# A change to a kernel

A Trainium2 kernel in raw Bass. Each change is traced through the code before it is run; then its result is given, and at the end why.

## The inputs

From the reference program:

~~~python
kernel_name = 'mk_flamingo_gated_d1_seqx_r4_7b5037'
~~~

The reference program's inputs, by name, type and shape:

~~~text
x: float32 [8, 512, 256]
ctx_1024: float32 [8, 512, 256]
g_xattn: float32 [1]
g_ffn: float32 [1]
L0_ffn_qweights: int32 [6, 256, 256]
L0_ffn_scales: float32 [6, 256, 16]
L0_ffn_biases: float32 [6, 256]
L0_ffn_lora_a: float32 [6, 32, 256]
L0_ffn_lora_b: float32 [6, 256, 32]
L0_ffn_ln_gamma: float32 [3, 256]
L0_ffn_ln_beta: float32 [3, 256]
~~~

## The kernel

This version passes the check below.

~~~python
from contextlib import ExitStack
import numpy as np
import concourse.bass as bass
from concourse import mybir
from concourse.alu_op_type import AluOpType as ALU
F32 = mybir.dt.float32
BF16 = mybir.dt.bfloat16
I32 = mybir.dt.int32
F32R = mybir.dt.float32r
ACT = mybir.ActivationFunctionType
B, S, D = 8, 512, 256
HEADS, HD = 16, 16
P = 128
T = S // P
NF = D // P
C = 64
NC = P // C
HH = HEADS // NF
SLOTS = 2
PAIRS = B // SLOTS
UNITS = SLOTS * T
PAIR_W = 2 * HD
BLOCKS = 3
LORA_ROWS = 3
LAYERS = 2 * BLOCKS
RANK = 32
GROUP = 16
QUERY_TILES = 4
BIAS_ROWS = 65
LN_EPS = 1e-5
LN_PASSES = BLOCKS + 1
C_ID, C_DIAG, C_PICK, C_CAUSAL, C_END = 0, P, 2 * P, 3 * P, 3 * P + C
def build(nc, x_d, ctx_d, gates_d, q_d, scale_d, bias_d, la_d, lbt_d, vec_d, const_d, tab_d, out_d):
    es = ExitStack()
    with es:
        def sb(name, shape, dt=F32):
            return es.enter_context(nc.sbuf_tensor(name, shape, dt))
        def before(name, shape):
            with nc.sbuf_tensor(name, shape, F32) as t:
                return t
        def sem(name):
            return es.enter_context(nc.semaphore(name))
        def per_slot(name):
            return [sem(f"{name}{s}") for s in range(SLOTS)]
        const = sb("const", [P, C_END])
        ident = const[:, C_ID:C_ID + P]
        diag16 = const[:, C_DIAG:C_DIAG + P]
        pick = const[:, C_PICK:C_PICK + P].rearrange("p (c n) -> p c n", c=NC)
        causal = const[:, C_CAUSAL:C_CAUSAL + C]
        tab = sb("tab", [P, T, 4, D])
        vec = sb("vec", [P, 3, BLOCKS, NF])
        gate = sb("gate", [P, 2])
        tanh_gate = sb("tanh_gate", [P, 2])
        minus_half = sb("minus_half", [P, T])
        w1 = sb("w1", [P, BLOCKS, NF, D])
        w2_hi = sb("w2_hi", [P, BLOCKS, NF, D], F32R)
        w2 = before("w2", [P, BLOCKS, NF, D])
        w2_lo = sb("w2_lo", [P, BLOCKS, NF, D], F32R)
        def weight(l):
            return w1[:, l // 2] if l % 2 == 0 else w2[:, l // 2]
        ones = sb("ones", [P, P], BF16)
        bias_rows = sb("bias_rows", [P, BLOCKS, D], BF16)
        x = sb("x", [P, SLOTS, T, D])
        ctx = sb("ctx", [P, SLOTS, T, D])
        v_chunk = sb("v_chunk", [P, SLOTS, T, HEADS, NC, HD])
        qr = sb("qr", [P, QUERY_TILES, D])
        kr = sb("kr", [P, SLOTS, T, D])
        q_prod = sb("q_prod", [P, 2, 2, D])
        k_prod = sb("k_prod", [P, 2, 2, D])
        qT = sb("qT", [P, SLOTS, NF, S])
        kT = sb("kT", [P, SLOTS, NF, S])
        q_wide = sb("q_wide", [P, SLOTS, NF, HH, S])
        u_exact = sb("u_exact", [P, NF, S])
        bias_h = u_exact[0:BIAS_ROWS].rearrange("p f n -> p (f n)")[:, 0:BLOCKS * D // 2].bitcast(BF16).rearrange(
            "p (b d) -> p b d", b=BLOCKS)
        intra = u_exact[:, 0].rearrange("p (b g n) -> p b g n", b=2, g=HEADS // 4)
        xstat = sb("xstat", [P, SLOTS, T, 6])
        xsum, minus_mean, xdiff = sb("xsum", [P, SLOTS, T]), sb("minus_mean", [P, SLOTS, T]), sb("xdiff", [P, SLOTS, T])
        xm2, xd2 = sb("xm2", [P, SLOTS, T]), sb("xd2", [P, SLOTS, T])
        xve = sb("xve", [P, SLOTS, T])
        row_gate = sb("row_gate", [P, SLOTS, T])
        xrs = sb("xrs", [P, SLOTS, T])
        st = sb("st", [P, SLOTS, 2, 2, 6])
        mv = sb("mv", [P, SLOTS, 2, 2, 2])
        ve = sb("ve", [P, SLOTS, 2, 2])
        nm = sb("nm", [P, SLOTS, 2, 2])
        nm2 = sb("nm2", [P, SLOTS, 2, 2])
        rs = sb("rs", [P, SLOTS, 2, 2])
        nb = sb("nb", [P, SLOTS, 2, 2])
        x1 = sb("x1", [P, SLOTS, T, D])
        zn = sb("zn", [P, SLOTS, T, D])
        shared = before("shared", [P, 4 * NF * S])
        state = shared[:, 0:2 * NF * S].rearrange("p (s r f n) -> p s r f n", s=SLOTS, r=4, f=NF)
        sT = shared[:, 2 * NF * S:3 * NF * S].rearrange("p (b h n) -> p b h n", b=2, h=HH)
        u_hi, u_lo = sb("u_hi", [P, NF, S], F32R), sb("u_lo", [P, NF, S], F32R)
        hT = [sb(f"h{s}", [P, NF, S]) for s in range(SLOTS - 1, -1, -1)][::-1]
        q_int = x1[:, :, :, :].rearrange("p s t d -> p (s t) d").bitcast(I32)
        q_int2 = zn[:, 0, :, :].bitcast(I32)
        bias_f = zn[0:BIAS_ROWS, 1, 0:BLOCKS, :]
        w_scale = shared[:, 0:NF * LAYERS * D].rearrange("p (k o) -> p k o", k=NF)
        la = shared[:, LAYERS * NF * D:(LAYERS * NF + 2) * D].rearrange("p (j o) -> p j o", j=2)
        lbt = shared[:, (LAYERS * NF + 2) * D:(LAYERS * NF + 4) * D].rearrange("p (j o) -> p j o", j=2)
        bank = [es.enter_context(nc.psum_tensor(f"bank{i}", [P, 512], F32)) for i in range(8)]
        const_in, vec_in, gate_in = sem("const_in"), sem("vec_in"), sem("gate_in")
        tab_in = [sem(f"tab_in{i}") for i in range(T // 2)]
        q_in, scale_in, lora_in, bias_in = sem("q_in"), sem("scale_in"), sem("lora_in"), sem("bias_in")
        x_in, ctx_in, wide_in = per_slot("x_in"), per_slot("ctx_in"), per_slot("wide_in")
        zn_moved = sem("zn_moved")
        v_zero, v_ready, wide_zero, ones_set, half_set = sem("v_zero"), sem("v_ready"), sem("wide_zero"), sem("ones_set"), sem("half_set")
        gate_tanh = sem("gate_tanh")
        bias_rounded, bias_rest, bias_set = sem("bias_rounded"), sem("bias_rest"), sem("bias_set")
        w_deq, w_scaled, lora_ps, w_ready = sem("w_deq"), sem("w_scaled"), sem("lora_ps"), sem("w_ready")
        x_stat, x_sum, x_mean, x_var = sem("x_stat"), sem("x_sum"), sem("x_mean"), sem("x_var")
        x_ve, x_rs, rg_ready = sem("x_ve"), sem("x_rs"), sem("rg_ready")
        q_mul, q_ready, k_mul, k_ready = sem("q_mul"), sem("q_ready"), sem("k_mul"), sem("k_ready")
        q_centred = sem("q_centred")
        t_ps, t_ev = sem("t_ps"), sem("t_ev")
        score_ps, score_ev = sem("score_ps"), sem("score_ev")
        state_ps, state_ev = sem("state_ps"), sem("state_ev")
        intra_ps, intra_ev = sem("intra_ps"), sem("intra_ev")
        tok_ps, x1_ready = sem("tok_ps"), sem("x1_ready")
        ln_st, ln_mv, ln_ve, ln_rs, ln_nb = sem("ln_st"), sem("ln_mv"), sem("ln_ve"), sem("ln_rs"), sem("ln_nb")
        zn_ready = sem("zn_ready")
        h_ps, h_ev_act, h_ev_dve = sem("h_ps"), sem("h_ev_act"), sem("h_ev_dve")
        y1_ps, z_ps, y2_ps, h_res = sem("y1_ps"), sem("z_ps"), sem("y2_ps"), sem("h_res")
        u_gelu = sem("u_gelu")
        u_lo_ready = [sem(f"u_lo_ready{f}") for f in range(NF)]
        w2_round, w2_rest = sem("w2_round"), sem("w2_rest")
        o_ps, o_ev = sem("o_ps"), sem("o_ev")
        x_v = x_d.rearrange("b (t p) d -> b p t d", p=P)
        ctx_v = ctx_d.rearrange("b (t p) d -> b p t d", p=P)
        out_v = out_d.rearrange("b (t p) d -> b p t d", p=P)
        def ln_event(k, s, d):
            return (k * SLOTS + s) * 2 + d
        LN_EVENTS = LN_PASSES * SLOTS * 2
        block = es.enter_context(nc.Block())
        @block.sync
        def _(sp):
            def load_x(p, s):
                sp.dma_start(x[:, s], x_v[SLOTS * p + s]).then_inc(x_in[s], 16)
            def load_ctx(p, s):
                sp.dma_start(ctx[:, s], ctx_v[SLOTS * p + s]).then_inc(ctx_in[s], 16)
            def load_tables(i):
                sp.dma_start(tab[:, 2 * i:2 * i + 2], tab_d[:, 2 * i:2 * i + 2]).then_inc(tab_in[i], 16)
            def spread_queries(p, s):
                sp.wait_ge(t_ev, 2 * UNITS * p + 2 * T * (s + 1))
                for h in range(HH):
                    rows = slice(h * HD, (h + 1) * HD)
                    sp.dma_start(q_wide[rows, s, :, h, :], qT[rows, s]).then_inc(wide_in[s], 16)
            def pair(p, more):
                if more:
                    for s in range(SLOTS):
                        sp.wait_ge(x1_ready, UNITS * p + T * (s + 1))
                        load_x(p + 1, s)
                        load_ctx(p + 1, s)
                    for s in range(SLOTS):
                        spread_queries(p + 1, s)
                for s in range(SLOTS):
                    sp.wait_ge(o_ev, 2 * SLOTS * p + 2 * (s + 1))
                    sp.dma_start(out_v[SLOTS * p + s], zn[:, s]).then_inc(zn_moved, 16)
            load_x(0, 0)
            load_tables(0)
            load_ctx(0, 0)
            load_tables(1)
            load_x(0, 1)
            load_ctx(0, 1)
            sp.dma_start(q_int, q_d[:, 0:8, :]).then_inc(q_in, 16)
            sp.dma_start(q_int2, q_d[:, 8:12, :]).then_inc(zn_moved, 16)
            groups = P // GROUP
            for k in range(NF):
                sp.dma_start(w_scale[:, k, :],
                             scale_d[k * groups:(k + 1) * groups].unsqueeze(1).broadcast_to([groups, GROUP, LAYERS * D])
                             ).then_inc(scale_in, 16)
            for s in range(SLOTS):
                sp.wait_ge(wide_zero, s + 1)
                spread_queries(0, s)
            with sp.Fori(0, PAIRS - 1) as p:
                pair(p, True)
            pair(PAIRS - 1, False)
            sp.wait_ge(zn_moved, 16 + 16 * SLOTS * PAIRS)
        @block.gpsimd
        def _(pool):
            def prepare_k(p, s, t):
                n = UNITS * p + T * s + t
                pool.wait_ge(ctx_in[s], 16 * p + 16)
                pool.tensor_tensor(k_prod[:, t % 2], ctx[:, s, t, :].unsqueeze(1).broadcast_to([P, 2, D]),
                                   tab[:, t, 2:4, :], ALU.mult).then_inc(k_mul, 1)
                pool.wait_ge(k_mul, n + 1)
                pairs = k_prod[:, t % 2].rearrange("p a (i r) -> p a i r", r=2)
                pool.tensor_tensor(kr[:, s, t, :].rearrange("p (i r) -> p i r", r=2), pairs[:, 0],
                                   pairs[:, 1, :, ::-1], ALU.add).then_inc(k_ready, 1)
            def prepare_q(p, s, t):
                n = UNITS * p + T * s + t
                u = T * s + t
                centred = qr[:, u % QUERY_TILES, :]
                pool.wait_ge(q_centred, n - UNITS + 1)
                pool.tensor_tensor(q_prod[:, t % 2], centred.unsqueeze(1).broadcast_to([P, 2, D]),
                                   tab[:, t, 0:2, :], ALU.mult).then_inc(q_mul, 1)
                pool.wait_ge(q_mul, n + 1)
                pairs = q_prod[:, t % 2].rearrange("p a (i r) -> p a i r", r=2)
                pool.tensor_tensor(centred.rearrange("p (i r) -> p i r", r=2), pairs[:, 0],
                                   pairs[:, 1, :, ::-1], ALU.add).then_inc(q_ready, 1)
            def gate_rows(p, s):
                pool.wait_ge(x_ve, SLOTS * p + s + 1)
                pool.tensor_tensor(xrs[:, s, :], xve[:, s, :], minus_half[:, :], ALU.pow).then_inc(x_rs, 1)
                pool.wait_ge(x_rs, SLOTS * p + s + 1)
                pool.tensor_tensor(row_gate[:, s, :], xrs[:, s, :], tanh_gate[:, 0:1].broadcast_to([P, T]),
                                   ALU.mult).then_inc(rg_ready, 1)
            def inverse_std(p, e):
                s, d = e // 2 % SLOTS, e % 2
                n = LN_EVENTS * p + e
                pool.wait_ge(ln_ve, 2 * n + 2)
                pool.tensor_tensor(rs[:, s, d], ve[:, s, d], minus_half[:, 0:2], ALU.pow).then_inc(ln_rs, 1)
                pool.wait_ge(ln_rs, n + 1)
                pool.tensor_tensor(nb[:, s, d], nm[:, s, d], rs[:, s, d], ALU.mult).then_inc(ln_nb, 1)
            def u_rest(p, blk, s):
                n = (BLOCKS * p + blk) * SLOTS + s
                pool.wait_ge(u_gelu, 2 * NF * n + 4)
                pool.tensor_tensor(u_lo[:, 1], u_exact[:, 1], u_hi[:, 1].bitcast(F32),
                                   ALU.subtract).then_inc(u_lo_ready[1], 1)
            def pair(p, more):
                for d in range(2):
                    inverse_std(p, ln_event(0, 0, d))
                for t in range(T - 1) if more else []:
                    prepare_k(p + 1, 0, t)
                for d in range(2):
                    inverse_std(p, ln_event(0, 1, d))
                    if more and d == 0:
                        prepare_k(p + 1, 0, T - 1)
                for blk in range(BLOCKS):
                    for s in range(SLOTS):
                        inverse_std(p, ln_event(blk + 1, s, 0))
                        if s == 1:
                            u_rest(p, blk, 0)
                        elif blk >= 1:
                            u_rest(p, blk - 1, 1)
                        inverse_std(p, ln_event(blk + 1, s, 1))
                        what, slot, t0 = ((prepare_q, 0, 0), (prepare_q, 0, 2), (prepare_k, 1, 0), (prepare_q, 1, 0),
                                          (prepare_k, 1, 2), (prepare_q, 1, 2))[SLOTS * blk + s]
                        for t in (t0, t0 + 1) if more else ():
                            what(p + 1, slot, t)
                for s in range(SLOTS) if more else []:
                    gate_rows(p + 1, s)
            pool.memset(minus_half[:, :], -0.5).then_inc(half_set, 1)
            pool.memset(ones[:, :], 1.0).then_inc(ones_set, 1)
            pool.memset(q_wide[:, 0].rearrange("p f h s -> p (f h s)"), 0.0).then_inc(wide_zero, 1)
            for s in range(SLOTS):
                for t in range(T):
                    pool.wait_ge(tab_in[t // 2], 16)
                    prepare_k(0, s, t)
                    if s == 1 and t % 2 == 1:
                        pool.wait_ge(bias_set, t // 2 + 2)
                        pool.tensor_tensor(bias_f, bias_f, bias_h[:, :, :], ALU.subtract).then_inc(bias_rest, 1)
            pool.wait_ge(half_set, 1)
            pool.wait_ge(gate_tanh, 1)
            for s in range(SLOTS):
                gate_rows(0, s)
            pool.memset(q_wide[:, 1].rearrange("p f h s -> p (f h s)"), 0.0).then_inc(wide_zero, 1)
            for b in range(BLOCKS):
                pool.wait_ge(w2_round, b + 1)
                pool.tensor_tensor(w2_lo[:, b], w2[:, b], w2_hi[:, b].bitcast(F32), ALU.subtract).then_inc(w2_rest, 1)
            with pool.Fori(0, PAIRS - 1) as p:
                pair(p, True)
            pair(PAIRS - 1, False)
        @block.scalar
        def _(act):
            act.dma_start(const[:, :], const_d).then_inc(const_in, 16)
            act.dma_start(bias_f, bias_d.partition_broadcast(BIAS_ROWS)).then_inc(bias_in, 16)
            act.dma_start(la[0:LORA_ROWS * RANK], la_d).then_inc(lora_in, 16)
            act.dma_start(lbt[0:LORA_ROWS * RANK], lbt_d).then_inc(lora_in, 16)
            act.dma_start(gate[:, :], gates_d.partition_broadcast(P)).then_inc(gate_in, 16)
            act.dma_start(vec[:, :, :, :], vec_d).then_inc(vec_in, 16)
            def normalise(p, e, src):
                s, d = e // 2 % SLOTS, e % 2
                act.wait_ge(ln_nb, LN_EVENTS * p + e + 1)
                for i in range(2):
                    act.activation(zn[:, s, 2 * d + i, :], src(s, d, i), ACT.Identity,
                                   bias=nb[:, s, d, i:i + 1], scale=rs[:, s, d, i:i + 1]).then_inc(zn_ready, 1)
            def from_x1(s, d, i):
                return x1[:, s, 2 * d + i, :]
            def from_y1(s, d, i):
                return bank[2 * s + d][:, i * D:(i + 1) * D]
            def evacuate_intra(p, u):
                act.wait_ge(intra_ps, 2 * UNITS * p + 2 * u + 2)
                if u >= 2:
                    act.wait_ge(tok_ps, UNITS * p + u - 1)
                act.activation(intra[:, u % 2].rearrange("p g n -> p (g n)"), bank[2 + u % 2][:, 0:256],
                               ACT.Copy).then_inc(intra_ev, 1)
            def spread_values(p, s, chunks=range(NC)):
                act.wait_ge(ctx_in[s], 16 * p + 16)
                for c in chunks:
                    rows = slice(c * C, (c + 1) * C)
                    act.activation(v_chunk[rows, s, :, :, c, :].rearrange("p t h e -> p (t h) e"),
                                   ctx[rows, s].rearrange("p t (h e) -> p (t h) e", e=HD),
                                   ACT.Copy).then_inc(v_ready, 1)
            def gelu(p, blk, s):
                n = (BLOCKS * p + blk) * SLOTS + s
                act.wait_ge(z_ps, n + 1)
                for dst in (u_hi, u_exact):
                    for f in range(NF):
                        act.activation(dst[:, f, :], bank[4 + 2 * s + f][:, :], ACT.Gelu,
                                       bias=vec[:, 1, blk, f:f + 1], scale=vec[:, 0, blk, f:f + 1]).then_inc(u_gelu, 1)
            def evacuate_qk(p, u, src):
                s, t = u // T, u % T
                act.wait_ge(t_ps, UNITS * p + u + 1)
                halves = src[:, :].rearrange("p (a n) -> p a n", a=4)
                cols = slice(t * P, (t + 1) * P)
                act.activation(qT[:, s, :, cols], halves[:, 0:NF], ACT.Copy).then_inc(t_ev, 1)
                act.activation(kT[:, s, :, cols], halves[:, NF:2 * NF], ACT.Copy).then_inc(t_ev, 1)
            def centre_queries(p, s, t):
                n = UNITS * p + T * s + t
                act.wait_ge(x_mean, UNITS // 2 * p + T // 2 * s + t // 2 + 1)
                act.wait_ge(t_ps, n + 2 - QUERY_TILES)
                for i in range(t, t + 2):
                    act.activation(qr[:, (T * s + i) % QUERY_TILES, :], x[:, s, i, :], ACT.Identity,
                                   bias=minus_mean[:, s, i:i + 1], scale=1.0).then_inc(q_centred, 1)
            def evacuate_h(p, s, f):
                act.wait_ge(h_ps, 3 * p + (f + 1 if s == 0 else 3))
                act.activation(hT[s][:, f, :], bank[6][:, :], ACT.Copy).then_inc(h_ev_act, 1)
            def pair(p, more):
                for u in range(UNITS):
                    evacuate_intra(p, u)
                    if u == T:
                        act.wait_ge(zn_moved, 16 + 16 * SLOTS * p)
                        for d in range(2):
                            normalise(p, ln_event(0, 0, d), from_x1)
                    if T < u < T + 1 + NF:
                        evacuate_h(p, 0, u - T - 1)
                normalise(p, ln_event(0, 1, 0), from_x1)
                if more:
                    centre_queries(p + 1, 0, 0)
                normalise(p, ln_event(0, 1, 1), from_x1)
                normalise(p, ln_event(1, 0, 0), from_y1)
                evacuate_h(p, 1, 0)
                normalise(p, ln_event(1, 0, 1), from_y1)
                for blk in range(BLOCKS):
                    for s in range(SLOTS):
                        e = SLOTS * blk + s
                        gelu(p, blk, s)
                        if blk + s < BLOCKS:
                            normalise(p, ln_event(blk + 1 + s, 1 - s, 0), from_y1)
                            if more and e in (0, 2, 3):
                                centre_queries(p + 1, *{0: (0, 2), 2: (1, 0), 3: (1, 2)}[e])
                            if more and e in (1, 4):
                                spread_values(p + 1, 0, range(e // 4, e // 4 + 1))
                            normalise(p, ln_event(blk + 1 + s, 1 - s, 1), from_y1)
                        if more and e in (1, 2):
                            for j in range(2):
                                evacuate_qk(p + 1, 2 * (e - 1) + j, bank[4 + 2 * s + j])
                for u in range(T, UNITS) if more else []:
                    evacuate_qk(p + 1, u, bank[u % 2])
                    if u == T + 1:
                        spread_values(p + 1, 1)
            act.wait_ge(const_in, 16)
            act.activation(v_chunk[:, :, :, :, :, :].rearrange("p s t h c e -> p (s t h c) e"),
                           const[:, 0:HD].unsqueeze(1).broadcast_to([P, SLOTS * T * HEADS * NC, HD]),
                           ACT.Copy, scale=0.0).then_inc(v_zero, 1)
            act.wait_ge(gate_in, 16)
            act.activation(tanh_gate[:, :], gate[:, :], ACT.Tanh).then_inc(gate_tanh, 1)
            act.wait_ge(v_zero, 1)
            spread_values(0, 0)
            def bias_part(j):
                act.activation(bias_h[:, :, :], bias_f, ACT.Copy).then_inc(bias_rounded, 1)
                act.wait_ge(bias_rounded, j + 1)
                act.activation(bias_rows[32 * j:32 * j + 1], bias_h[32 * j:32 * j + 1], ACT.Copy).then_inc(bias_set, 1)
            act.wait_ge(bias_in, 16)
            act.wait_ge(bias_set, 1)
            for u in range(UNITS):
                evacuate_qk(0, u, bank[6 + u % 2])
                if u in (1, 3, 7):
                    j = (u - 1) // 2 if u < 7 else 2
                    if j > 0:
                        act.wait_ge(bias_rest, j)
                    bias_part(j)
                if u == T - 1:
                    act.wait_ge(q_in, 16)
                    act.wait_ge(zn_moved, 16)
                    for l in range(LAYERS):
                        src = q_int[:, 2 * l:2 * l + 2, :] if l < 4 else q_int2[:, 2 * l - 8:2 * l - 6, :]
                        act.activation(weight(l), src, ACT.Copy, bias=-1.0, scale=1.0 / 7.5).then_inc(w_deq, 1)
                    spread_values(0, 1)
            act.wait_ge(w_ready, LAYERS)
            for b in range(BLOCKS):
                act.activation(w2_hi[:, b], w2[:, b], ACT.Copy).then_inc(w2_round, 1)
            act.wait_ge(vec_in, 16)
            with act.Fori(0, PAIRS - 1) as p:
                pair(p, True)
            pair(PAIRS - 1, False)
        @block.vector
        def _(dve):
            def x_statistics(p, s, t):
                n = UNITS * p + T * s + t
                m = UNITS // 2 * p + T // 2 * s + t // 2
                two = slice(t, t + 2)
                dve.wait_ge(x_in[s], 16 * p + 16)
                for i in range(t, t + 2):
                    dve.bn_stats(xstat[:, s, i, :], x[:, s, i, :]).then_inc(x_stat, 1)
                dve.wait_ge(x_stat, n + 2)
                dve.tensor_tensor(xsum[:, s, two], xstat[:, s, two, 1], xstat[:, s, two, 4],
                                  ALU.add).then_inc(x_sum, 1)
                dve.wait_ge(x_sum, m + 1)
                dve.tensor_scalar(minus_mean[:, s, two], xsum[:, s, two], -0.5, None, ALU.mult).then_inc(x_mean, 1)
                if t == T - 2:
                    b = SLOTS * p + s
                    dve.tensor_tensor(xdiff[:, s, :], xstat[:, s, :, 1], xstat[:, s, :, 4],
                                      ALU.subtract).then_inc(x_var, 1)
                    dve.scalar_tensor_tensor(xm2[:, s, :], xstat[:, s, :, 2], D * LN_EPS, xstat[:, s, :, 5],
                                             ALU.add, ALU.add).then_inc(x_var, 1)
                    dve.wait_ge(x_var, 3 * b + 2)
                    dve.scalar_tensor_tensor(xd2[:, s, :], xdiff[:, s, :], 0.25, xdiff[:, s, :],
                                             ALU.mult, ALU.mult).then_inc(x_var, 1)
                    dve.wait_ge(x_var, 3 * b + 3)
                    dve.scalar_tensor_tensor(xve[:, s, :], xm2[:, s, :], 1.0 / D, xd2[:, s, :],
                                             ALU.mult, ALU.add).then_inc(x_ve, 1)
            def prepare_first_q(s, t):
                dve.wait_ge(x_mean, T // 2 * s + t // 2 + 1)
                for i in range(t, t + 2):
                    dve.scalar_tensor_tensor(q_prod[:, i % 2], x[:, s, i, :].unsqueeze(1).broadcast_to([P, 2, D]),
                                             minus_mean[:, s, i:i + 1], tab[:, i, 0:2, :], ALU.add,
                                             ALU.mult).then_inc(q_mul, 1)
                for i in range(t, t + 2):
                    u = T * s + i
                    dve.wait_ge(q_mul, u + 1)
                    if u >= QUERY_TILES:
                        dve.wait_ge(t_ps, u - QUERY_TILES + 1)
                    pairs = q_prod[:, i % 2].rearrange("p a (i r) -> p a i r", r=2)
                    dve.tensor_tensor(qr[:, u % QUERY_TILES, :].rearrange("p (i r) -> p i r", r=2), pairs[:, 0],
                                      pairs[:, 1, :, ::-1], ALU.add).then_inc(q_ready, 1)
            def statistics(p, e, src, todo=range(2)):
                s, d = e // 2 % SLOTS, e % 2
                m = LN_EVENTS * p + e
                n = 2 * m
                for i in todo:
                    dve.bn_stats(st[:, s, d, i, :], src(s, d, i)).then_inc(ln_st, 1)
                if 1 not in todo:
                    return
                dve.wait_ge(ln_st, n + 2)
                dve.scalar_tensor_tensor(nm2[:, s, d], st[:, s, d, :, 1], -1.0, st[:, s, d, :, 4],
                                         ALU.mult, ALU.subtract).then_inc(ln_mv, 1)
                for i in range(2):
                    dve.bn_aggr(mv[:, s, d, i, :], st[:, s, d, i, :]).then_inc(ln_mv, 1)
                dve.wait_ge(ln_mv, 3 * m + 3)
                dve.tensor_scalar(ve[:, s, d], mv[:, s, d, :, 1], LN_EPS, None, ALU.add).then_inc(ln_ve, 1)
                dve.tensor_scalar(nm[:, s, d], nm2[:, s, d], 0.5, None, ALU.mult).then_inc(ln_ve, 1)
            def x1_statistics(p, u):
                dve.wait_ge(x1_ready, UNITS * p + u + 1)
                statistics(p, ln_event(0, u // T, u % T // 2), lambda s, d, i: x1[:, s, 2 * d + i, :],
                           range(u % 2, u % 2 + 1))
            def y1_statistics(p, blk, s, halves=range(2)):
                for d in halves:
                    dve.wait_ge(y1_ps, ((BLOCKS * p + blk) * SLOTS + s) * 2 + d + 1)
                    statistics(p, ln_event(blk + 1, s, d), lambda s, d, i: bank[2 * s + d][:, i * D:(i + 1) * D])
            def evacuate_scores(p, i):
                dve.wait_ge(score_ps, 2 * UNITS * p + i + 1)
                if i >= 2:
                    dve.wait_ge(intra_ps, 2 * UNITS * p + i - 1)
                dve.tensor_tensor(sT[:, i % 2], bank[i % 2][:, :].rearrange("p (h n) -> p h n", h=HH),
                                  causal.unsqueeze(1).broadcast_to([P, HH, C]), ALU.mult).then_inc(score_ev, 1)
            def evacuate_state(p, s, k):
                n = (NC * T - 1) * (SLOTS * p + s) + k
                dve.wait_ge(state_ps, n + 1)
                u_read = T * s + (k - 3) // NC
                if k >= 3:
                    dve.wait_ge(tok_ps, UNITS * p + u_read + 1)
                quarters = [P, NF, P // PAIR_W, PAIR_W]
                dve.tensor_tensor(
                    state[:, s, (k + 1) % 4].rearrange("p f (j n) -> p f j n", n=PAIR_W),
                    bank[6 + s][:, 0:NF * PAIR_W].rearrange("p (f n) -> p f n", f=NF).unsqueeze(2).broadcast_to(quarters),
                    diag16.rearrange("p (j n) -> p j n", n=PAIR_W).unsqueeze(1).broadcast_to(quarters),
                    ALU.mult).then_inc(state_ev, 1)
            def residual_x1(p, u):
                s, t = u // T, u % T
                dve.wait_ge(tok_ps, UNITS * p + u + 1)
                dve.scalar_tensor_tensor(x1[:, s, t, :], bank[4 + u % 2][:, 0:256], row_gate[:, s, t:t + 1],
                                         x[:, s, t, :], ALU.mult, ALU.add).then_inc(x1_ready, 1)
            def evacuate_h(p):
                dve.wait_ge(h_ps, 3 * p + 3)
                dve.tensor_copy(hT[1][:, 1, :], bank[7][:, :]).then_inc(h_ev_dve, 1)
            def u_rest(p, blk, s, f=0):
                n = (BLOCKS * p + blk) * SLOTS + s
                dve.wait_ge(u_gelu, 2 * NF * n + NF + f + 1)
                dve.tensor_tensor(u_lo[:, f], u_exact[:, f], u_hi[:, f].bitcast(F32),
                                  ALU.subtract).then_inc(u_lo_ready[f], 1)
            def residual_h(p, blk, s):
                n = (BLOCKS * p + blk) * SLOTS + s
                for f in range(NF):
                    dve.wait_ge(y2_ps, NF * n + f + 1)
                    dve.scalar_tensor_tensor(hT[s][:, f, :], bank[2 * s + f][:, :], vec[:, 2, blk, f:f + 1],
                                             hT[s][:, f, :], ALU.add, ALU.add).then_inc(h_res, 1)
            def output(p, s):
                for d in range(2):
                    dve.wait_ge(o_ps, (SLOTS * p + s) * 2 + d + 1)
                    dve.scalar_tensor_tensor(zn[:, s, 2 * d:2 * d + 2, :].rearrange("p t d -> p (t d)"),
                                             bank[4 + 2 * s + d][:, :], tanh_gate[:, 1:2],
                                             x1[:, s, 2 * d:2 * d + 2, :].rearrange("p t d -> p (t d)"),
                                             ALU.mult, ALU.add).then_inc(o_ev, 1)
            def pair(p, more):
                dve.wait_ge(rg_ready, SLOTS * (p + 1))
                for i in range(2 * UNITS):
                    u, f = i // 2, i % 2
                    evacuate_scores(p, i)
                    if i >= 1 and (i - 1) % (NC * T) < NC * T - 1:
                        evacuate_state(p, (i - 1) // (NC * T), (i - 1) % (NC * T))
                    if f == 1 and u >= 1:
                        residual_x1(p, u - 1)
                        x1_statistics(p, u - 1)
                if more:
                    x_statistics(p + 1, 0, 0)
                residual_x1(p, UNITS - 1)
                x1_statistics(p, UNITS - 1)
                y1_statistics(p, 0, 0)
                evacuate_h(p)
                if more:
                    x_statistics(p + 1, 0, 2)
                for blk in range(BLOCKS):
                    for s in range(SLOTS):
                        if blk + s < BLOCKS:
                            y1_statistics(p, blk + s, 1 - s, range(0, 1))
                            u_rest(p, blk, s)
                            y1_statistics(p, blk + s, 1 - s, range(1, 2))
                        else:
                            for f in range(NF):
                                u_rest(p, blk, s, f)
                            output(p, 0)
                        residual_h(p, blk, s)
                        if more and (blk, s) in ((0, 0), (0, 1)):
                            x_statistics(p + 1, 1, 2 * s)
                output(p, 1)
            dve.memset(bias_rows[:, :, :].rearrange("p b d -> p (b d)"), 0.0).then_inc(bias_set, 1)
            for s in range(SLOTS):
                for t in range(0, T, 2):
                    dve.wait_ge(tab_in[t // 2], 16)
                    x_statistics(0, s, t)
                    prepare_first_q(s, t)
            dve.wait_ge(scale_in, 16 * NF)
            for l in range(LAYERS):
                dve.wait_ge(w_deq, l + 1)
                dve.tensor_tensor(weight(l), weight(l), w_scale[:, :, l * D:(l + 1) * D], ALU.mult).then_inc(w_scaled, 1)
            for l in range(LAYERS):
                dve.wait_ge(w_scaled, l + 1)
                dve.wait_ge(lora_ps, l + 1)
                dve.tensor_tensor(weight(l).rearrange("p k o -> p (k o)"), bank[l][:, :],
                                  weight(l).rearrange("p k o -> p (k o)"), ALU.add).then_inc(w_ready, 1)
            dve.wait_ge(gate_tanh, 1)
            dve.wait_ge(const_in, 16)
            dve.wait_ge(vec_in, 16)
            with dve.Fori(0, PAIRS - 1) as p:
                pair(p, True)
            pair(PAIRS - 1, False)
        @block.tensor
        def _(pe):
            def transpose_qk(p, u, dst):
                s, t = u // T, u % T
                pe.wait_ge(q_ready, UNITS * p + u + 1)
                pe.wait_ge(k_ready, UNITS * p + u + 1)
                for a, src in enumerate((qr[:, u % QUERY_TILES], kr[:, s, t])):
                    for f in range(NF):
                        col = (a * NF + f) * P
                        last = pe.transpose(dst[:, col:col + P], src[:, f * P:(f + 1) * P], ident)
                last.then_inc(t_ps, 1)
            def scores(p, i):
                u, f = i // 2, i % 2
                s, t = u // T, u % T
                if u % T == 0 and f == 0:
                    pe.wait_ge(wide_in[s], 16 * HH * (p + 1))
                    pe.wait_ge(t_ev, 2 * UNITS * (p + 1))
                    pe.wait_ge(v_ready, NC * (SLOTS * p + s + 1))
                    pe.wait_ge(ctx_in[s], 16 * (p + 1))
                if i >= 2:
                    pe.wait_ge(score_ev, 2 * UNITS * p + i - 1)
                for c in range(NC):
                    cols = slice(t * P + c * C, t * P + (c + 1) * C)
                    last = pe.matmul(bank[i % 2][c * C:(c + 1) * C, :], kT[:, s, f, cols], q_wide[:, s, f, :, cols],
                                     start=True, stop=True)
                last.then_inc(score_ps, 1)
            def update_state(p, s, k):
                t, c = k // NC, k % NC
                n = (NC * T - 1) * (SLOTS * p + s) + k
                if k >= 1:
                    pe.wait_ge(state_ev, n)
                elif s == 0:
                    pe.wait_ge(t_ev, 2 * UNITS * (p + 1))
                for f in range(NF):
                    for j in range(P // PAIR_W):
                        heads = slice(HH * f + 2 * j, HH * f + 2 * j + 2)
                        cols = slice(PAIR_W * j, PAIR_W * (j + 1))
                        last = pe.matmul(bank[6 + s][cols, f * PAIR_W:(f + 1) * PAIR_W],
                                         kr[:, s, t, f * P + PAIR_W * j:f * P + PAIR_W * (j + 1)],
                                         v_chunk[:, s, t, heads, c, :],
                                         start=(k == 0 and f == 0), stop=(k == NC * T - 2), skip_group_check=True)
                last.then_inc(state_ps, 1)
            def intra_chunk(p, i):
                u, f = i // 2, i % 2
                s, t = u // T, u % T
                pe.wait_ge(score_ev, 2 * UNITS * p + i + 1)
                if f == 0 and u >= 2:
                    pe.wait_ge(intra_ev, UNITS * p + u - 1)
                for h in range(HH):
                    head = HH * f + h
                    j, g = head % 4, head // 4
                    last = pe.matmul(bank[2 + u % 2][32 * j:32 * (j + 1), g * C:(g + 1) * C],
                                     v_chunk[:, s, t, head].rearrange("p c e -> p (c e)"), sT[:, i % 2, h, :],
                                     start=True, stop=True)
                last.then_inc(intra_ps, 1)
            def to_tokens(p, u):
                s, t = u // T, u % T
                pe.wait_ge(intra_ev, UNITS * p + u + 1)
                if u >= 2:
                    pe.wait_ge(x1_ready, UNITS * p + u - 1)
                k = min(NC * t, NC * T - 2)
                pe.wait_ge(state_ev, (NC * T - 1) * (SLOTS * p + s) + k + 1)
                out = bank[4 + u % 2]
                for c in range(NC):
                    chunk = NC * t + c
                    rows = slice(c * C, (c + 1) * C)
                    first = True
                    if chunk > 0:
                        for f in range(NF):
                            pe.matmul(out[rows, f * P:(f + 1) * P], qT[:, s, f, chunk * C:(chunk + 1) * C],
                                      state[:, s, chunk % 4, f, :], start=first, stop=False, skip_group_check=True)
                            first = False
                    for g in range(HEADS // 4):
                        last = pe.matmul(out[rows, g * C:(g + 1) * C], intra[:, u % 2, g, :], pick[:, c, :],
                                         start=first, stop=True, skip_group_check=True)
                        first = False
                last.then_inc(tok_ps, 1)
            def transpose_half(dst, s, f):
                for t in range(T):
                    last = pe.transpose(dst[:, t * P:(t + 1) * P], zn[:, s, t, f * P:(f + 1) * P], ident)
                return last
            def h_to_features(p):
                pe.wait_ge(zn_ready, 2 * LN_EVENTS * p + 2 * ln_event(0, 1, 1) + 2)
                pe.wait_ge(h_ev_act, 3 * p + NF)
                for f in range(NF):
                    last = transpose_half(bank[6 + f], 1, f)
                last.then_inc(h_ps, 1)
            def h_half_to_features(p, f):
                if f == 0:
                    pe.wait_ge(zn_ready, 2 * LN_EVENTS * p + 2 * ln_event(0, 0, 1) + 2)
                else:
                    pe.wait_ge(h_ev_act, 3 * p + f)
                transpose_half(bank[6], 0, f).then_inc(h_ps, 1)
            def linear1_head(p, blk, s, t):
                n = (BLOCKS * p + blk) * SLOTS + s
                if t == 0 and blk == 0:
                    pe.wait_ge(h_ev_act, 3 * p + NF + s)
                    if s == 1:
                        pe.wait_ge(h_ev_dve, p + 1)
                elif blk > 0 and t % 2 == 0:
                    pe.wait_ge(h_res, NF * (n - SLOTS) + 1 + t // 2)
                out = bank[2 * s + t // 2][:, (t % 2) * D:(t % 2 + 1) * D]
                pe.matmul(out, ones[:, :], bias_rows[:, blk, :], start=(t % 2 == 0), stop=False, skip_group_check=True)
                pe.matmul(out, hT[s][:, 0, t * P:(t + 1) * P], w1[:, blk, 0, :], start=False, stop=False,
                          skip_group_check=True)
            def linear1_tail(p, blk, s, t):
                n = (BLOCKS * p + blk) * SLOTS + s
                if blk > 0 and t == 0:
                    pe.wait_ge(h_res, NF * (n - SLOTS) + 2)
                out = bank[2 * s + t // 2][:, (t % 2) * D:(t % 2 + 1) * D]
                last = pe.matmul(out, hT[s][:, 1, t * P:(t + 1) * P], w1[:, blk, 1, :], start=False, stop=True,
                                 skip_group_check=True)
                if t % 2 == 1:
                    last.then_inc(y1_ps, 1)
            def linear1(p, blk, s, tiles=range(T)):
                for t in tiles:
                    linear1_head(p, blk, s, t)
                    linear1_tail(p, blk, s, t)
            def z_to_features(p, blk, s, d, more):
                pe.wait_ge(zn_ready, 2 * LN_EVENTS * p + 2 * ln_event(blk + 1, s, d) + 2)
                e = SLOTS * blk + s
                if more and d == 0 and e in (3, 4):
                    pe.wait_ge(t_ev, 2 * UNITS * (p + 1) + 4 * (e - 3) + 4)
                for f in range(NF):
                    for t in range(2 * d, 2 * d + 2):
                        last = pe.transpose(bank[4 + 2 * s + f][:, t * P:(t + 1) * P],
                                            zn[:, s, t, f * P:(f + 1) * P], ident)
                if d == 1:
                    last.then_inc(z_ps, 1)
            def linear2(p, blk, s):
                n = (BLOCKS * p + blk) * SLOTS + s
                if blk == 0 and s == 0:
                    pe.wait_ge(w2_rest, BLOCKS)
                pe.wait_ge(u_gelu, 2 * NF * n + NF)
                for f in range(NF):
                    for i, (w, k) in enumerate((w, k) for k in range(NF) for w in (w2_hi, w2_lo)):
                        pe.matmul(bank[2 * s + f][:, :], w[:, blk, k, f * P:(f + 1) * P], u_hi[:, k, :],
                                  start=(i == 0), stop=False)
                for f in range(NF):
                    for k in range(NF):
                        if f == 0:
                            pe.wait_ge(u_lo_ready[k], n + 1)
                        last = pe.matmul(bank[2 * s + f][:, :], w2_hi[:, blk, k, f * P:(f + 1) * P], u_lo[:, k, :],
                                         start=False, stop=(k == NF - 1))
                    last.then_inc(y2_ps, 1)
            def h_to_tokens(p, s):
                n = (BLOCKS * p + BLOCKS - 1) * SLOTS + s
                for f in range(NF):
                    pe.wait_ge(h_res, NF * n + f + 1)
                    for t in range(T):
                        col = (t % 2) * D + f * P
                        last = pe.transpose(bank[4 + 2 * s + t // 2][:, col:col + P],
                                            hT[s][:, f, t * P:(t + 1) * P], ident)
                        if f == NF - 1 and t % 2 == 1:
                            last.then_inc(o_ps, 1)
            def transpose_next(p, s, free, turn):
                for j in range(2):
                    u = T * s + 2 * turn + j
                    if s == 1 and turn == 1:
                        pe.wait_ge(t_ev, 2 * UNITS * (p + 1) + 2 * (u - 2) + 2)
                    transpose_qk(p + 1, u, bank[free + j])
            def pair(p, more):
                for i in range(2 * UNITS):
                    u, f = i // 2, i % 2
                    scores(p, i)
                    if i >= 1:
                        intra_chunk(p, i - 1)
                        if (i - 1) % (NC * T) < NC * T - 1:
                            update_state(p, (i - 1) // (NC * T), (i - 1) % (NC * T))
                    if f == 0 and T + 2 <= u < T + 2 + NF:
                        h_half_to_features(p, u - T - 2)
                    if f == 1 and u >= 1:
                        to_tokens(p, u - 1)
                intra_chunk(p, 2 * UNITS - 1)
                to_tokens(p, UNITS - 1)
                linear1(p, 0, 0)
                h_to_features(p)
                for blk in range(BLOCKS):
                    for s in range(SLOTS):
                        other = blk + s < BLOCKS
                        z_to_features(p, blk, s, 0, more)
                        for t in range(2) if other else []:
                            linear1_head(p, blk + s, 1 - s, t)
                        z_to_features(p, blk, s, 1, more)
                        if other:
                            for t in range(2):
                                linear1_tail(p, blk + s, 1 - s, t)
                            linear1(p, blk + s, 1 - s, range(2, T))
                        else:
                            h_to_tokens(p, 0)
                            if more:
                                transpose_next(p, 1, 0, 0)
                        linear2(p, blk, s)
                        e = SLOTS * blk + s
                        if more and e in (1, 2):
                            transpose_next(p, 0, 4 + 2 * s, e - 1)
                if more:
                    transpose_next(p, 1, 0, 1)
                h_to_tokens(p, 1)
            def lora_product(l):
                rows = slice(RANK * (l % LORA_ROWS), RANK * (l % LORA_ROWS + 1))
                for k in range(NF):
                    last = pe.matmul(bank[l][:, k * D:(k + 1) * D], la[rows, l // LORA_ROWS, k * P:(k + 1) * P],
                                     lbt[rows, l // LORA_ROWS, :], start=True, stop=True)
                last.then_inc(lora_ps, 1)
            pe.wait_ge(const_in, 16)
            pe.wait_ge(lora_in, 32)
            for u in range(UNITS):
                if u >= 2:
                    pe.wait_ge(t_ev, 2 * u - 2)
                transpose_qk(0, u, bank[6 + u % 2])
                if u == 1 or u == 3:
                    for l in range(LAYERS // 2 * (u // 2), LAYERS // 2 * (u // 2 + 1)):
                        lora_product(l)
            pe.wait_ge(w_ready, LAYERS)
            pe.wait_ge(bias_set, 4)
            pe.wait_ge(ones_set, 1)
            with pe.Fori(0, PAIRS - 1) as p:
                pair(p, True)
            pair(PAIRS - 1, False)
def constants():
    f = np.float32
    lin = np.linspace(np.log(1.0 / 32.0), np.log(1.0 / 512.0), HEADS).astype(f)
    gamma = (f(1.0) - np.exp(lin)).astype(f).astype(np.float64)
    pos = np.arange(S, dtype=f)
    base = ((np.arange(0, HD, 2, dtype=f) + f(0.4 * HD)) / f(1.4 * HD)).astype(np.float64)
    scale = base[None, :] ** (pos.astype(np.float64) / 512.0)[:, None]
    inv_freq = (1.0 / 10000.0 ** (np.arange(HD // 2, dtype=f) / f(HD // 2))).astype(f)
    angle = (pos[:, None] * inv_freq[None, :]).astype(f).astype(np.float64)
    decay = gamma[None, :] ** (pos.astype(np.float64) - S // 2)[:, None]
    def table(trig, sign, scl, dec):
        return dec[:, :, None, None] * (trig * scl)[:, None, :, None] * np.array(sign)[None, None, None, :]
    tabs = [table(np.cos(angle), [1, 1], scale, decay), table(np.sin(angle), [1, -1], scale, decay),
            table(np.cos(angle), [1, 1], 1 / scale, 1 / decay), table(np.sin(angle), [1, -1], 1 / scale, 1 / decay)]
    tab = np.stack([a.reshape(T, P, D) for a in tabs], axis=2).transpose(1, 0, 2, 3)
    i = np.arange(P)
    const = np.zeros((P, C_END), f)
    const[:, C_ID:C_ID + P] = np.eye(P)
    const[:, C_DIAG:C_DIAG + P] = i[:, None] // HD == i[None, :] // HD
    for c in range(NC):
        for j in range(4):
            for e in range(HD):
                const[32 * j + HD * c + e, C_PICK + c * C + HD * j + e] = 1
    const[:, C_CAUSAL:C_CAUSAL + C] = np.arange(C)[None, :] >= i[:, None] % C
    return const, np.ascontiguousarray(tab.astype(f))
def kernel(x, ctx_1024, g_xattn, g_ffn, L0_ffn_qweights, L0_ffn_scales, L0_ffn_biases, L0_ffn_lora_a, L0_ffn_lora_b,
           L0_ffn_ln_gamma, L0_ffn_ln_beta):
    import concourse.bacc as bacc
    from concourse.bass_utils import run_bass_kernel_spmd
    def c(a):
        return np.ascontiguousarray(a)
    def rows_below(a):
        return c(a.reshape(-1, LORA_ROWS, RANK, D).transpose(1, 2, 0, 3).reshape(LORA_ROWS * RANK, -1, D))
    const, tab = constants()
    q, biases = np.asarray(L0_ffn_qweights), np.asarray(L0_ffn_biases)
    vec = np.stack([np.asarray(L0_ffn_ln_gamma), np.asarray(L0_ffn_ln_beta), biases[1::2]])
    arrays = {
        "x": c(x), "ctx": c(ctx_1024),
        "gates": c(np.concatenate([np.asarray(g_xattn), np.asarray(g_ffn)])),
        "qweights": c(q.transpose(2, 0, 1).reshape(NF, P, LAYERS, D).transpose(1, 2, 0, 3).reshape(P, LAYERS * NF, D)),
        "scales": c(np.asarray(L0_ffn_scales).transpose(2, 0, 1).reshape(D // GROUP, LAYERS * D)),
        "bias1": c(biases[0::2]),
        "lora_a": rows_below(np.asarray(L0_ffn_lora_a)),
        "lora_bt": rows_below(np.asarray(L0_ffn_lora_b).transpose(0, 2, 1)),
        "vectors": c(vec.reshape(3, BLOCKS, NF, P).transpose(3, 0, 1, 2)),
        "const": const, "tables": tab,
    }
    nc = bacc.Bacc("TRN2", target_bir_lowering=False, num_devices=1)
    args = [nc.dram_tensor(f"in_{k}", a.shape, mybir.dt.from_np(a.dtype), kind="ExternalInput").ap()
            for k, a in arrays.items()]
    out = nc.dram_tensor("out", (B, S, D), F32, kind="ExternalOutput").ap()
    build(nc, *args, out)
    r = run_bass_kernel_spmd(nc, [{f"in_{k}": a for k, a in arrays.items()}], core_ids=[0])
    return r.results[0]["out"]
~~~

## The check

Each version is built for the chip and then run in the instruction-level simulator with its race detector on. The run must end, and the outputs must be finite and agree with the reference within bounds. A version can fail by a data race, a semaphore race, a deadlock, NaN or inf, wrong values, a read of memory that it has not written, or a refusal by the build. The simulator fills memory that was never written with NaN and refuses most reads of bytes that still belong to an earlier tile.

## Change 1, to the kernel above

~~~diff
--- before.py
+++ after.py
@@ -103,7 +103,8 @@
         bank = [es.enter_context(nc.psum_tensor(f"bank{i}", [P, 512], F32)) for i in range(8)]
         const_in, vec_in, gate_in = sem("const_in"), sem("vec_in"), sem("gate_in")
         tab_in = [sem(f"tab_in{i}") for i in range(T // 2)]
-        q_in, scale_in, lora_in, bias_in = sem("q_in"), sem("scale_in"), sem("lora_in"), sem("bias_in")
+        q_in, lora_in, bias_in = sem("q_in"), sem("lora_in"), sem("bias_in")
+        scale_in = [sem(f"scale_in{k}") for k in range(NF)]
         x_in, ctx_in, wide_in = per_slot("x_in"), per_slot("ctx_in"), per_slot("wide_in")
         zn_moved = sem("zn_moved")
         v_zero, v_ready, wide_zero, ones_set, half_set = sem("v_zero"), sem("v_ready"), sem("wide_zero"), sem("ones_set"), sem("half_set")
@@ -170,7 +171,7 @@
             for k in range(NF):
                 sp.dma_start(w_scale[:, k, :],
                              scale_d[k * groups:(k + 1) * groups].unsqueeze(1).broadcast_to([groups, GROUP, LAYERS * D])
-                             ).then_inc(scale_in, 16)
+                             ).then_inc(scale_in[k], 16)
             for s in range(SLOTS):
                 sp.wait_ge(wide_zero, s + 1)
                 spread_queries(0, s)
@@ -241,6 +242,9 @@
                             what(p + 1, slot, t)
                 for s in range(SLOTS) if more else []:
                     gate_rows(p + 1, s)
+            def bias_less_row(j):
+                pool.wait_ge(bias_set, j + 2)
+                pool.tensor_tensor(bias_f, bias_f, bias_h[:, :, :], ALU.subtract).then_inc(bias_rest, 1)
             pool.memset(minus_half[:, :], -0.5).then_inc(half_set, 1)
             pool.memset(ones[:, :], 1.0).then_inc(ones_set, 1)
             pool.memset(q_wide[:, 0].rearrange("p f h s -> p (f h s)"), 0.0).then_inc(wide_zero, 1)
@@ -248,13 +252,13 @@
                 for t in range(T):
                     pool.wait_ge(tab_in[t // 2], 16)
                     prepare_k(0, s, t)
-                    if s == 1 and t % 2 == 1:
-                        pool.wait_ge(bias_set, t // 2 + 2)
-                        pool.tensor_tensor(bias_f, bias_f, bias_h[:, :, :], ALU.subtract).then_inc(bias_rest, 1)
+                if s == 0:
+                    bias_less_row(0)
             pool.wait_ge(half_set, 1)
             pool.wait_ge(gate_tanh, 1)
             for s in range(SLOTS):
                 gate_rows(0, s)
+            bias_less_row(1)
             pool.memset(q_wide[:, 1].rearrange("p f h s -> p (f h s)"), 0.0).then_inc(wide_zero, 1)
             for b in range(BLOCKS):
                 pool.wait_ge(w2_round, b + 1)
@@ -367,19 +371,22 @@
             act.wait_ge(bias_set, 1)
             for u in range(UNITS):
                 evacuate_qk(0, u, bank[6 + u % 2])
-                if u in (1, 3, 7):
-                    j = (u - 1) // 2 if u < 7 else 2
-                    if j > 0:
-                        act.wait_ge(bias_rest, j)
-                    bias_part(j)
+                if u == 1:
+                    bias_part(0)
                 if u == T - 1:
                     act.wait_ge(q_in, 16)
                     act.wait_ge(zn_moved, 16)
                     for l in range(LAYERS):
                         src = q_int[:, 2 * l:2 * l + 2, :] if l < 4 else q_int2[:, 2 * l - 8:2 * l - 6, :]
                         act.activation(weight(l), src, ACT.Copy, bias=-1.0, scale=1.0 / 7.5).then_inc(w_deq, 1)
-                    spread_values(0, 1)
+                if u == T + 1:
+                    act.wait_ge(bias_rest, 1)
+                    bias_part(1)
+            spread_values(0, 1)
+            act.wait_ge(bias_rest, 2)
+            bias_part(2)
             act.wait_ge(w_ready, LAYERS)
+            act.wait_ge(bias_set, 4)
             for b in range(BLOCKS):
                 act.activation(w2_hi[:, b], w2[:, b], ACT.Copy).then_inc(w2_round, 1)
             act.wait_ge(vec_in, 16)
@@ -532,12 +539,14 @@
                     dve.wait_ge(tab_in[t // 2], 16)
                     x_statistics(0, s, t)
                     prepare_first_q(s, t)
-            dve.wait_ge(scale_in, 16 * NF)
+            for k in range(NF):
+                dve.wait_ge(scale_in[k], 16)
+                for l in range(LAYERS):
+                    dve.wait_ge(w_deq, l + 1)
+                    dve.tensor_tensor(weight(l)[:, k], weight(l)[:, k], w_scale[:, k, l * D:(l + 1) * D],
+                                      ALU.mult).then_inc(w_scaled, 1)
             for l in range(LAYERS):
-                dve.wait_ge(w_deq, l + 1)
-                dve.tensor_tensor(weight(l), weight(l), w_scale[:, :, l * D:(l + 1) * D], ALU.mult).then_inc(w_scaled, 1)
-            for l in range(LAYERS):
-                dve.wait_ge(w_scaled, l + 1)
+                dve.wait_ge(w_scaled, LAYERS + l + 1)
                 dve.wait_ge(lora_ps, l + 1)
                 dve.tensor_tensor(weight(l).rearrange("p k o -> p (k o)"), bank[l][:, :],
                                   weight(l).rearrange("p k o -> p (k o)"), ALU.add).then_inc(w_ready, 1)
@@ -648,6 +657,9 @@
                         pe.wait_ge(h_ev_dve, p + 1)
                 elif blk > 0 and t % 2 == 0:
                     pe.wait_ge(h_res, NF * (n - SLOTS) + 1 + t // 2)
+                if blk == 0 and s == 0 and t == 0:
+                    pe.wait_ge(bias_set, 4)
+                    pe.wait_ge(ones_set, 1)
                 out = bank[2 * s + t // 2][:, (t % 2) * D:(t % 2 + 1) * D]
                 pe.matmul(out, ones[:, :], bias_rows[:, blk, :], start=(t % 2 == 0), stop=False, skip_group_check=True)
                 pe.matmul(out, hT[s][:, 0, t * P:(t + 1) * P], w1[:, blk, 0, :], start=False, stop=False,
@@ -762,8 +774,6 @@
                     for l in range(LAYERS // 2 * (u // 2), LAYERS // 2 * (u // 2 + 1)):
                         lora_product(l)
             pe.wait_ge(w_ready, LAYERS)
-            pe.wait_ge(bias_set, 4)
-            pe.wait_ge(ones_set, 1)
             with pe.Fori(0, PAIRS - 1) as p:
                 pair(p, True)
             pair(PAIRS - 1, False)
~~~

### Trace

1. The hunks, in order.
- H1, H2: `scale_in` becomes two semaphores; the DMA into `w_scale[:, k, :]` increments `scale_in[k]` by 16.
- H3, H4 (pool): the subtraction `bias_f -= bias_h` becomes `bias_less_row(j)`, waiting `bias_set >= j + 2`, incrementing `bias_rest`. Row 0 moves to just after the four `prepare_k(0, 0, t)`; row 1 moves to after `gate_rows`.
- H5 (act): `bias_part(0)` stays at u=1; `bias_part(1)` moves to u=5; `spread_values(0, 1)` and `bias_part(2)` move behind the loop; a wait `bias_set >= 4` is added before the `w2_hi` copies.
- H6 (dve): scaling is split per k, 12 increments of `w_scaled`; the add waits `LAYERS + l + 1`.
- H7, H8 (pe): waits on `bias_set >= 4` and `ones_set >= 1` move from the prologue into `linear1_head` for blk=s=t=0.

2. H1, H2. Each `scale_in[k]` has one DMA and one wait for 16. Only that DMA can meet it. One more semaphore is far inside 256. Closed.

3. H6 counts. Order is k=0: l=0..5 gives `w_scaled` 1..6; k=1: l=0..5 gives 7..12. The add for l waits 7+l: l=0 waits 7, l=3 waits 10, l=5 waits 12, each the k=1 multiply of that layer, and the k=0 one came earlier from the same engine. `weight(l)[:, k]` is [128, 256], as is `w_scale[:, k, l*D:(l+1)*D]`; both start at partition 0. Every read follows `w_deq >= l + 1`. All `w_scale` reads precede `w_ready` 6, which PE still waits on before the loop, so `state`/`sT` in `shared` are rewritten only afterwards. Sound.

4. Values of `bias_set`. The DVE memset gives 1; ACT waits for it before the loop; `bias_part(0)`, `(1)`, `(2)` give 2, 3, 4. Pool row 0 waits 2, row 1 waits 3. ACT waits `bias_rest` 1 before part 1 and 2 before part 2. The write of `bias_h` in part j+1 follows the pool's read through `bias_rest`; the pool's wait on `bias_set` follows the row copy that read `bias_h`, which itself followed `bias_rounded >= j + 1`. Pool row 1 rereads `bias_f` written by row 0 through `bias_rest` 1 → ACT → `bias_set` 3. The arithmetic sequence (round, copy row 32j, subtract) is unchanged.

5. Can the new order deadlock? Pool row 0 needs ACT at u=1: `t_ps` 2, needing `q_ready` 2 and `k_ready` 2, both issued before. ACT u=2, 3 need `k_ready` 3, 4, issued before row 0. ACT u=4, 5 need `k_ready` 5, 6, issued after row 0, which is not blocked. At u=5 `bias_rest` 1 is already coming. Pool `gate_rows(0, s)` waits `x_ve` 1, 2 from DVE; the second comes from `x_statistics(0, 1, 2)`, behind `prepare_first_q(1, 0)`, which waits `t_ps` 1 and 2. Row 1 waits `bias_set` 3 from u=5. ACT then finishes u=6, 7 (`k_ready` 8 precedes `gate_rows`), spreads values, meets `bias_rest` 2, and runs part 2. `w_ready` 6 needs `w_deq` (u=3) and `lora_ps`. No cycle.

6. `spread_values(0, 1)` moved. It keeps `ctx_in[1] >= 16` and lies after `v_zero`. `v_ready` still runs 1, 2 for slot 0 and 3, 4 for slot 1; `scores` at i=8 waits 4. ACT reaches it without needing the PE pair loop. Closed by that wait.

7. Aliases of `bias_h`. It is `u_exact` partitions 0..64, bytes 0..1535 of each row. `intra` is `u_exact[:, 0]`, bytes 0..2047, so they overlap. The first write of `intra` is ACT's `evacuate_intra(0, 0)`. The last reads of `bias_h` are the pool's row 1 and ACT's part 2 row copy. The added `act.wait_ge(bias_set, 4)` sits before the loop and covers part 2; `bias_rest` 2 covers the pool. This is the line that replaces the old path through PE.

8. Aliases of `bias_f`. It is `zn[0:65, 1, 0:3, :]`. The next writer of `zn[:, 1]` is ACT's `normalise(0, ln_event(0, 1, 0))`. Its last read is the first activation of part 2, completed before `bias_rounded` 3; the pool's last write precedes `bias_rest` 2. Both waits are on ACT before the loop. `q_int2` is `zn[:, 0]` and `q_int` is `x1`, read at u=3 and covered through `w_deq` → `w_ready`. No overlap left open.

9. H7. The first reader of `ones` and `bias_rows` is the matmul in `linear1_head(p, 0, 0, 0)`, reached from `linear1(p, 0, 0)`. The new waits stand directly above it. Every later `linear1_head` is issued behind that wait. Both semaphores stay at final values 4 and 1, so the wait on trips p=1, 2, 3 passes at once, with no later increments to confuse it.

10. H8: what else did the removed prologue wait `bias_set >= 4` order? In the old code part 2 came after `evacuate_qk(0, 7, bank[7])`, so PE's loop started after ACT's evacuations. Now PE has `w_ready` 6, which goes back to ACT's u=3, and its own prologue wait `t_ev >= 12` at u=7, which goes back to u=5. The banks at stake are 6 and 7, read by ACT at u=6, 7, and `qT`/`kT`. The first instruction of the pair, `scores(0, 0)`, executes `pe.wait_ge(t_ev, 2 * UNITS * (p + 1))`, which is 16, all sixteen copies. `update_state(0, 0, 0)` writes `bank[6]` after the same wait; `bank[7]` is first written at i=9, behind it. Banks 0..5 hold the LoRA products, read by DVE before `w_ready` 6. Closed by `t_ev >= 16`.

11. Other orderings that hung on that wait. DVE's `evacuate_scores` writes `sT`, offsets 2048..3071 of `shared`, which overlaps `w_scale` (0..3071), not `la`/`lbt` (3072..4095). It follows `score_ps`, hence PE's `w_ready` wait. The `before` tensors: `w2` shares its address with the next allocation `w2_lo`, and `shared` with `u_hi`, `u_lo` and the `hT` buffers that follow. Pool's `w2_lo` write follows `w2_round`. `const`, `vec` and `tanh_gate` readers keep their own waits.

12. Pool neighbours. `bias_less_row(0)` lies between `prepare_k(0,0,3)` and `prepare_k(0,1,0)`. The reuse of `k_prod[:, 0]` at n=4 follows the wait `k_mul >= 4`, whose multiply was issued after the add of n=2, as before. `bias_less_row(1)` precedes the `q_wide[:, 1]` memset, on unrelated bytes. `wide_zero` 2 is delayed until ACT's u=5; SP's `spread_queries(0, 1)` needs `t_ev` 16 anyway, and ACT does not wait on SP there.

13. Weighing. No fault was found: counts agree, no cycle exists, operands remain SBUF-only on the pool. The riskiest newly exposed accesses are PE's write of `bank[6]`/`bank[7]` against ACT's last prologue evacuations, closed by `pe.wait_ge(t_ev, 2 * UNITS * (p + 1))`, and ACT's `intra` write over `bias_h`, closed by `act.wait_ge(bias_set, 4)`. The version is expected to pass.

Verdict before the run: it passes the check (chance of passing: 88 in 100).

### Result

The version passed the check.

## Why change 1 passed

A near version failed with a data race:

~~~text
RaceCondition: Single-core race (core 0)
WRITE(u_exact) without proper synchronization with prior op READ(u_exact) which is Activation instruction #40, but this WRITE is only synchronized with Activation instructions through #39.
Prior Instruction I-700 : ACT Activation wait:S[bias_rounded]>=3 out=[dt.bfloat16@bias_rows_set+49152:[[768, 1], [1, 768]]] in=[dt.bfloat16@u_exact_set+131072:[[2048, 1], [1, 768]], 0, 1, 0] func=ActivationFunctionType.Copy  update:S[bias_set]++1
[cut]
~~~

From that version to this one:

~~~diff
--- before.py
+++ after.py
@@ -387,4 +387,5 @@
             bias_part(2)
             act.wait_ge(w_ready, LAYERS)
+            act.wait_ge(bias_set, 4)
             for b in range(BLOCKS):
                 act.activation(w2_hi[:, b], w2[:, b], ACT.Copy).then_inc(w2_round, 1)
~~~

The version holds because the last read of `bias_h` is ordered before its bytes are reused. `bias_h` is 1536 bytes per row of `u_exact`, and `intra` is `u_exact[:, 0]`, so they overlap. Before the change, `pe.wait_ge(bias_set, 4)` stood ahead of the PE loop, and the order reached ACT through `intra_ps`. The change moves that wait into `linear1_head`, which comes after the first `evacuate_intra`. The added `act.wait_ge(bias_set, 4)` restores the order, since only the row copy of `bias_part(2)` raises `bias_set` to 4.

The near version lacks that line. Its prior instruction I-700 waits `bias_rounded >= 3`, reads `u_exact` at offset 131072 (64 × 2048) and writes `bias_rows` at 49152 (64 × 768). That is the row copy for j = 2, on partition 64. The write is cut from the message. The code identifies it: the first write of `u_exact` after `bias_part(2)` is ACT's `evacuate_intra` for u = 0, writing `intra[:, 0]`. It is ordered only through #39, and the read is #40.

The deciding rule comes from the message: a write over bytes that an earlier ACT instruction reads must be synchronized with that read, by a wait or an explicit drain, and queue order does not count. The effect on a chip is not run.

The trace in hindsight. Step 7 decided it: it found the overlap of `bias_h` (bytes 0..1535) with `intra`, and named `act.wait_ge(bias_set, 4)` as the replacement for the old path through PE. The near version's race confirms that this line is needed. 

Step 11 rested on a guess about the allocator when it said which tensors share addresses with the `before` tensors `w2` and `shared`; that placement is not printed. Step 12 closed the `k_prod` reuse partly on "as before". The pass shows no fault at either place in the simulator, though it does not confirm the placement, and it settles there the deadlock question of step 5 and the banks 6 and 7 of step 10; it settles nothing about the chip.

To carry over. When a prologue wait is moved later on one engine, list every order that passed through it to other engines, including a later write over an aliased scratch view such as `intra` over `bias_h`. Check that the writer still has a wait, its own or through a chain of other engines, or an explicit drain that covers the last read, even when reader and writer are the same engine.
